# A change to a kernel

A Trainium2 kernel in raw Bass. Each change is traced through the code before it is run; then its result is given, and at the end why.

## The inputs

The reference program's inputs, by name, type and shape:

~~~text
x: float32 [4096, 128]
adj: float32 [4096, 4096]
L0_gnn_W: float32 [128, 128]
L0_gnn_b: float32 [128]
L1_gnn_gat_W: float32 [3, 128, 128]
L1_gnn_gat_a: float32 [3, 256, 1]
L1_gnn_edge_Wih: float32 [384, 128]
L1_gnn_edge_Whh: float32 [384, 128]
L1_gnn_edge_bih: float32 [384]
L1_gnn_edge_bhh: float32 [384]
L1_gnn_node_Wih: float32 [384, 128]
L1_gnn_node_Whh: float32 [384, 128]
L1_gnn_node_bih: float32 [384]
L1_gnn_node_bhh: float32 [384]
L2_gnn_W: float32 [128, 128]
L2_gnn_bias: float32 [128]
L2_gnn_b: float32 [1]
L3_gnn_evals: float32 [4096]
L3_gnn_t: float32 [1]
~~~

## The kernel

This version passes the check below. Parts that the changes do not touch are left out, as marked.

~~~python
from contextlib import ExitStack, contextmanager
import concourse.bass as bass
from concourse import mybir
ALU = mybir.AluOpType
ACT = mybir.ActivationFunctionType
F32 = mybir.dt.float32
BF16 = mybir.dt.bfloat16
I32 = mybir.dt.int32
AX_X = mybir.AxisListType.X
P = 128
N = 4096
D = 128
NT = N // P
HEADS = 3
RING = 4
# ... lines 16 to 18 left out
CH = 1024
TPC = CH // P
NCH = N // CH
# ... lines 22 to 39 left out
def build(nc, t_in, out):
    with ExitStack() as ctx:
# ... lines 42 to 69 left out
        adj, adjT, adjC = t_in["adj"], t_in["adjT_blk"], t_in["adj_cols"]
# ... lines 71 to 133 left out
        with ExitStack() as c01:
# ... lines 135 to 245 left out
            s_blk = [sem(f"blk0_in{i}") for i in range(RING)]
            s_agg, s_ev, s_c = sem("agg0_psum"), sem("agg0_read"), sem("chain0b")
            s_c2, s_ta, s_fa = sem("chain0c"), sem("root0b_in"), sem("root0b_out")
            with nc.Block() as block:
                @block.sync
                def _(sp):
                    def load(t, u, r):
                        wait_from(sp, s_agg, t - RING + 1)
                        sp.dma_start(ring[u][:, :], adjT[t]).then_inc(s_blk[u], 16)
                    tiles(sp, load, RING)
                @block.tensor
                def _(pe):
                    def aggregate(t, u, r):
                        pe.wait_ge(s_blk[u], r * 16 + 16)
# ... lines 260 to 399 left out
        with c1:
            with ca:
# ... lines 402 to 406 left out
                s_blk = [sem(f"blk1_in{i}") for i in range(RING)]
# ... lines 408 to 415 left out
                with ExitStack() as cp:
# ... lines 417 to 424 left out
                    with nc.Block() as block:
                        @block.sync
                        def _(sp):
# ... lines 428 to 430 left out
                            for i in range(RING):
                                sp.dma_start(ring[i][:, :], adjT[i]).then_inc(s_blk[i], 16)
# ... lines 433 to 474 left out
                with cl:
# ... lines 476 to 483 left out
                    with nc.Block() as block:
                        @block.sync
                        def _(sp):
                            def load(t, u, r, signed):
# ... lines 488 to 491 left out
                                sp.dma_start(ring[u][:, :], adjT[t]).then_inc(s_blk[u], 16)
                            either_way(sp, load)
                        @block.vector
                        def _(dve):
                            def masks(t, u, r, signed):
                                dve.wait_ge(s_blk[u], r * 16 + 16)
# ... lines 498 to 508 left out
                        def _(pe):
                            def sums(t, u, r, signed):
                                pe.wait_ge(s_blk[u], r * 16 + 16)
# ... lines 512 to 567 left out
                                        link(nc.vector.tensor_tensor(rem[:, h * NT:(h + 1) * NT],
                                                                     rem[:, h * NT:(h + 1) * NT],
                                                                     p3[:, :, KROWS * h + k], ALU.subtract))
                            nc.vector.tensor_copy(rem[:, 0:1], rem[:, 0:1]).then_inc(s_e, 1)
                        @block.tensor
                        def _(pe):
                            pe.wait_ge(s_e, 1)
                            nc.tensor.transpose(ps[0:HEADS * NT, 6, 0:P], esc[:, 0:HEADS * NT], ident[:, :])
                            nc.tensor.transpose(ps[0:HEADS * NT, 6, P:2 * P], esc[:, HEADS * NT:], ident[:, :])\
                                .then_inc(s_row, 1)
                            for q in range(NT // 4):
                                if q >= 2:
                                    pe.wait_ge(s_pe_, q - 1)
                                for k in range(4):
                                    t = 4 * q + k
                                    last = nc.tensor.transpose(
                                        ps[:, q % 2, :].bitcast(BF16)[:, k * P:(k + 1) * P], pcol[:, t * P:(t + 1) * P],
                                        identb[:, :])
                                last.then_inc(s_pt, 1)
                        @block.scalar
                        def _(act):
                            act.wait_ge(s_row, 1)
                            nc.scalar.copy(e_rows[0:HEADS * NT, 0:2 * P], ps[0:HEADS * NT, 6, 0:2 * P]).then_inc(s_ec, 1)
                            nc.scalar.activation(e_rows[0:HEADS * NT, 2 * P:3 * P], ps[0:HEADS * NT, 6, 0:P], ACT.Copy,
                                                 scale=-1.0).then_inc(s_ec, 1)
                            act.wait_ge(s_ec, 2)
                            for s in range(3):
                                act.dma_start(e_dram[s * HEADS:(s + 1) * HEADS, :].rearrange("h (t p) -> (h t) p", p=P),
                                              e_rows[0:HEADS * NT, s * P:(s + 1) * P]).then_inc(s_wr, 16)
                            for q in range(NT // 4):
                                act.wait_ge(s_pt, q + 1)
                                nc.scalar.copy(prow[:, q * 512:(q + 1) * 512],
                                               ps[:, q % 2, :].bitcast(BF16)[:, 0:512]).then_inc(s_pe_, 1)
                            act.wait_ge(s_wr, 48)
                with ExitStack() as cg:
                    own = gru_buffers(cg, "edge")
                    wih, whh = sb("edge_wih", [P, 384], c=cg), sb("edge_whh", [P, 384], c=cg)
                    braw, bias = sb("edge_braw", [P, 768], c=cg), sb("edge_bias", [P, 512], c=cg)
                    s_row = sem("gat_row_in")
                    s_in, s_b, s_dn = sem("edge_in"), sem("edge_bias_ready"), sem("edge_out")
                    s_fin, pe_f, act_f, dve_f = gru(ns, x, x, ns, wih, whh, bias, diag, own, "edge")
                    with nc.Block() as block:
                        @block.sync
                        def _(sp):
                            sp.dma_start(wih[:, :], t_in["edge_WihT"]).then_inc(s_in, 16)
                            sp.dma_start(whh[:, :], t_in["edge_WhhT"]).then_inc(s_in, 16)
                            sp.dma_start(braw[:, :], t_in["edge_b"].broadcast_to([P, 768])).then_inc(s_in, 16)
                            s_ebc = sem("e_rows_in")
                            for h in range(HEADS):
                                sp.dma_start(ebc[:, h * N:(h + 1) * N],
                                             e_dram[2 * HEADS + h:2 * HEADS + h + 1, :]
                                             .broadcast_to([P, N])).then_inc(s_ebc, 16)
                            for c in range(NCH):
                                sp.dma_start(row[:, c * CH:(c + 1) * CH],
                                             adj[0:P, c * CH:(c + 1) * CH]).then_inc(s_row, 16)
                            for q in range(NT // 4):
                                sp.wait_ge(s_fin, 7 * (q + 1))
                                sp.dma_start(edge_dram[:, q * 512:(q + 1) * 512],
                                             ns[:, q * 512:(q + 1) * 512]).then_inc(s_dn, 16)
                            sp.wait_ge(s_ebc, 16 * HEADS)
                            sp.wait_ge(s_dn, 16 * NT // 4)
                        @block.tensor
                        def _(pe):
                            pe.wait_ge(s_in, 48)
                            pe_f(pe)
                        @block.scalar
                        def _(act):
                            act_f(act)
                        @block.vector
                        def _(dve):
                            dve.wait_ge(s_in, 48)
                            gru_bias(dve, Chain(dve, s_b), braw, bias)
                            dve_f(dve)
            SLOTS, EXPD, WGT, LAG = 6, 3, 3, 5
            with ExitStack() as cl:
                blk = [sb(f"at{i}", [P, N], c=cl) for i in range(2)]
                score = sb("score", [P, SLOTS * CH], c=cl)
                maskT = [sb(f"maskT{i}", [P, N], BF16, c=cl) for i in range(2)]
                expd = [sb(f"expd{i}", [P, CH], c=cl) for i in range(EXPD)]
                wgt = [sb(f"wgt{i}", [P, CH], c=cl) for i in range(WGT)]
# ... lines 648 to 654 stand in the diff
                nmax = [stats[:, 3 * Q + i * HEADS:3 * Q + (i + 1) * HEADS] for i in range(2)]
                iden = [stats[:, 3 * Q + (2 + i) * HEADS:3 * Q + (3 + i) * HEADS] for i in range(2)]
                nbig = moments[:, :].bitcast(BF16)
                nrem = stats[:, 3 * Q + 4 * HEADS:3 * Q + 5 * HEADS]
                s_mask, s_top, s_nm, s_den = [sem(f"gat_{k}") for k in (
                    "mask_steps", "max", "negmax", "den")]
                s_blk = [sem(f"gat_blk_in{i}") for i in range(2)]
                s_part, s_mcol, s_mtr, s_mrow, s_lt, s_x, s_r, s_b, s_num = [sem(f"gat_{k}") for k in (
                    "part_steps", "mcol", "mcol_T", "mrow", "mask", "exponent", "expd", "weighted", "summed")]
                s_e, s_es = sem("gat_es_steps"), sem("gat_es")
                s_eout = [sem(f"gat_es_out{i}") for i in range(2)]
                s_dz, s_rz, s_inv = sem("gat_diag_cleared"), sem("gat_row_diag_cleared"), sem("gat_inverse_steps")
                s_id2, s_init = sem("gat_init"), sem("gat_mcol_init")
                def blocks(eng, body, start=0):
                    for t in range(start, 2):
                        body(t, t, 2)
                    with eng.Fori(1, NT // 2 - 1) as r:
                        body(r * 2, 0, 2)
                        body(r * 2 + 1, 1, 2)
                    body(NT - 2, 0, 1)
                    body(NT - 1, 1, 0)
                with nc.Block() as block:
                    @block.sync
                    def _(sp):
                        with only_if_signed(sp, False):
                            def rows(t):
                                for c in range(NCH):
                                    wait_from(sp, s_top, t * Q - NCH + c + 1)
                                    sp.dma_start(row[:, c * CH:(c + 1) * CH],
                                                 adj[bass.ts(t, P), c * CH:(c + 1) * CH]).then_inc(s_row, 16)
# ... lines 685 to 693 stand in the diff
                                    rows(t + 1)
                                sp.wait_ge(s_b, (t - 1) * Q)
                                sp.dma_start(blk[u][:, :], adjT[t]).then_inc(s_blk[u], 16)
                                store(t - 2, u)
                            blocks(sp, load, start=2)
                            for u in range(2):
                                store(NT - 2 + u, u)
                            for u in range(2):
                                sp.wait_ge(s_eout[u], 16 * NT // 2)
                    @block.vector
                    def _(dve):
                        with only_if_signed(dve, False):
                            def row_diagonal(t):
                                dve.wait_ge(s_row, (t + 1) * 16 * NCH)
                                d = row[:, bass.ts(t, P)]
                                nc.vector.tensor_tensor(d, d, offdiag[:, :], ALU.mult).then_inc(s_rz, 1)
                            def row_mask(t, c):
                                if c == 0:
                                    dve.wait_ge(s_rz, t + 1)
                                piece = row[:, c * CH:(c + 1) * CH]
                                nc.vector.tensor_scalar(piece, piece, 0.0, BIG, ALU.is_equal,
                                                        ALU.mult).then_inc(s_mask, 1)
                            def row_piece(t, u, k):
                                h, c = k // NCH, k % NCH
                                slot = k % SLOTS
                                nc.vector.tensor_tensor_reduce(score[:, slot * CH:(slot + 1) * CH],
                                                               row[:, c * CH:(c + 1) * CH],
                                                               ebc[:, h * N + c * CH:h * N + (c + 1) * CH], 1.0, BIG / 2,
                                                               ALU.add, ALU.min, mx[:, k:k + 1]).then_inc(s_top, 1)
                                if c < NCH - 1:
                                    return
                                dve.wait_ge(s_top, t * Q + k + 1)
                                nc.vector.tensor_reduce(nmax[u][:, h:h + 1], mx[:, h * NCH:(h + 1) * NCH], AX_X,
                                                        ALU.min).then_inc(s_nm, 1)
                            def slot_free(t, k):
                                wait_from(dve, s_den, t * Q + k + 1 - SLOTS)
                            def max_step(t, u, n):
                                if n == 0:
                                    dve.wait_ge(s_nm, (t + 1) * HEADS)
                                    wait_from(dve, s_mtr, t)
                                else:
                                    dve.wait_ge(s_part, t * 4 + n)
                                src, k = nmax[u] if n < 2 else nrem, n // 2
                                part = mcol[:, PARTS + k:PARTS + k + 2 * (P + KROWS) + 1:P + KROWS]
                                if n % 2 == 0:
                                    nc.vector.tensor_copy(part, src[:, :]).then_inc(s_part if n < 4 else s_mcol, 1)
                                else:
                                    nc.vector.tensor_tensor(nrem[:, :], src[:, :], part, ALU.subtract).then_inc(s_part, 1)
                            def clear_diagonal(t, u, r16):
                                dve.wait_ge(s_blk[u], r16)
                                d = blk[u][:, bass.ts(t, P)]
                                nc.vector.tensor_tensor(d, d, offdiag[:, :], ALU.mult).then_inc(s_dz, 1)
                            def weigh(t, u, q):
                                c = q % NCH
                                if q == 0:
                                    dve.wait_ge(s_dz, t + 1)
                                dve.wait_ge(s_r, t * Q + q + 1)
                                wait_from(dve, s_num, t * Q + q + 1 - WGT)
                                nc.vector.tensor_tensor(wgt[q % WGT][:, :], expd[q % EXPD][:, :], blk[u][:, c * CH:(c + 1) * CH],
                                                        ALU.mult).then_inc(s_b, 1)
                            def inverse_step(t, u, n):
                                if n == 0:
                                    dve.wait_ge(s_den, (t + 1) * Q)
                                    wait_from(dve, s_es, t - 1)
                                    nc.vector.tensor_reduce(iden[u][:, :], den[u].rearrange("p (h c) -> p h c", c=NCH), AX_X,
                                                            ALU.add).then_inc(s_inv, 1)
                                    return
                                dve.wait_ge(s_inv, t * 3 + n)
                                if n == 1:
                                    nc.vector.tensor_scalar(iden[u][:, :], iden[u][:, :], 1e-30, float(HEADS),
                                                            ALU.max, ALU.mult).then_inc(s_inv, 1)
                                else:
                                    nc.vector.reciprocal(iden[u][:, :], iden[u][:, :]).then_inc(s_inv, 1)
                            def combine_step(t, u, h):
                                a = ps[:, 4 + u, h * D:(h + 1) * D]
                                if h == 0:
                                    dve.wait_ge(s_inv, t * 3 + 3)
                                    dve.wait_ge(s_num, (t + 1) * Q)
                                    if not (isinstance(t, int) and t < 2):
                                        dve.wait_ge(s_eout[u], (t - u) * 8)
                                    ins = nc.vector.tensor_scalar(es[u][:, :], a, iden[u][:, 0:1], None, ALU.mult)
                                else:
                                    dve.wait_ge(s_e, t * 2 + h)
                                    ins = nc.vector.scalar_tensor_tensor(out=es[u][:, :], in0=a, scalar=iden[u][:, h:h + 1],
                                                                         in1=es[u][:, :], op0=ALU.mult, op1=ALU.add)
                                ins.then_inc(s_e if h < HEADS - 1 else s_es, 1)
                            nc.vector.tensor_scalar(nbig[:, :], identb[:, :], -BIG, None, ALU.mult).then_inc(s_id2, 1)
                            nc.vector.memset(mcol[:, :], 0.0).then_inc(s_id2, 1)
                            dve.wait_ge(s_id2, 2)
                            for h in range(HEADS):
                                for k in range(PARTS):
                                    at = h * P + h * KROWS + k
                                    last = nc.vector.memset(mcol[:, at:at + 1], 1.0)
                            last.then_inc(s_init, 1)
                            dve.wait_ge(s_init, 1)
                            for t in range(2):
                                row_diagonal(t)
                                for k in range(Q):
                                    if k < NCH:
                                        row_mask(t, k)
                                        dve.wait_ge(s_mask, t * NCH + k + 1)
                                    slot_free(t, k)
                                    row_piece(t, t, k)
                                for n in range(5):
                                    max_step(t, t, n)
                                if t == 0:
                                    clear_diagonal(0, 0, 16)
# ... lines 801 to 807 stand in the diff
                                        dve.wait_ge(s_mask, (t + 2) * NCH + pieces[0] + 1)
                                    for k in pieces:
# ... lines 810 to 823 stand in the diff
                                        clear_diagonal(t + 1, 1 - u, (t + 1 - (1 - u)) * 8 + 16)
                                    if 4 <= q < 4 + HEADS and later:
                                        combine_step(t - 1, 1 - u, q - 4)
                                    if 1 <= q < 4 and not later:
                                        inverse_step(0, 0, q - 1)
                                    if 7 <= q < 10 and left:
                                        inverse_step(t + 1, 1 - u, q - 7)
                                if not left:
                                    for h in range(HEADS):
                                        combine_step(t, u, h)
                            blocks(dve, body)
                    @block.tensor
                    def _(pe):
                        with only_if_signed(pe, False):
                            def exponents(t, u, q):
                                h, c = q // NCH, q % NCH
                                wait_from(pe, s_r, t * Q + q - 1)
                                if q == 0:
                                    pe.wait_ge(s_mrow, t + 1)
                                if h == 0:
                                    pe.wait_ge(s_lt, t * NCH + c + 1)
                                for b in range(CH // 512):
                                    bank = 2 * (q % 2) + b
                                    nc.tensor.matmul(ps[:, bank, :], nbig[:, :],
                                                     maskT[u][:, c * CH + b * 512:c * CH + (b + 1) * 512],
                                                     start=True, stop=False, skip_group_check=True)
                                    for k in range(4):
                                        j = c * TPC + b * 4 + k
                                        last = nc.tensor.matmul(ps[:, bank, k * P:(k + 1) * P], prow[:, j * P:(j + 1) * P],
                                                                mrow[u][:, h * P:(h + 1) * P], start=False, stop=True,
                                                                skip_group_check=True)
                                last.then_inc(s_x, 1)
                            def weighted_sum(t, u, q):
                                h, c = q // NCH, q % NCH
                                pe.wait_ge(s_b, t * Q + q + 1)
                                if q == 0:
                                    wait_from(pe, s_es, t - 1)
                                for k in range(TPC):
                                    j = c * TPC + k
                                    last = nc.tensor.matmul(ps[:, 4 + u, h * D:(h + 1) * D],
                                                            wgt[q % WGT][:, k * P:(k + 1) * P],
                                                            hW[:, (j * HEADS + h) * D:(j * HEADS + h + 1) * D],
                                                            start=(j == 0), stop=(j == NT - 1))
                                last.then_inc(s_num, 1)
                            def turn_max(t):
                                pe.wait_ge(s_mcol, t + 1)
                                wait_from(pe, s_mrow, t)
                                for h in range(HEADS):
                                    last = nc.tensor.transpose(ps[:, 6, :].bitcast(BF16)[:, h * P:(h + 1) * P],
                                                               mcol[:, h * P:(h + 1) * P], identb[:, :])
                                last.then_inc(s_mtr, 1)
                            pe.wait_ge(s_init, 1)
                            turn_max(0)
                            exponents(0, 0, 0)
                            exponents(0, 0, 1)
                            def body(t, u, left):
                                for q in range(Q):
                                    if q + 2 < Q:
                                        exponents(t, u, q + 2)
                                    elif left:
                                        exponents(t + 1, 1 - u, q + 2 - Q)
                                    weighted_sum(t, u, q)
                                    if q == 3 and left:
                                        turn_max(t + 1)
                            blocks(pe, body)
                    @block.scalar
                    def _(act):
                        with only_if_signed(act, False):
                            def row_sum(t, u, k):
                                slot = k % SLOTS
                                act.wait_ge(s_nm, t * HEADS + k // NCH + 1)
                                if k == 0:
                                    wait_from(act, s_inv, (t - 1) * 3)
                                piece = score[:, slot * CH:(slot + 1) * CH]
                                nc.scalar.activation(piece, piece, ACT.Exp, scale=-1.0, bias=nmax[u][:, k // NCH:k // NCH + 1],
                                                     accum_out=den[u][:, k:k + 1]).then_inc(s_den, 1)
                            def mask_chunk(t, u, c):
                                if c == 0:
                                    act.wait_ge(s_dz, t + 1)
                                    wait_from(act, s_x, (t - 1) * Q)
                                nc.scalar.activation(maskT[u][:, c * CH:(c + 1) * CH], blk[u][:, c * CH:(c + 1) * CH],
# ... lines 905 to 908 left out
                            def body(t, u, left):
                                for q in range(Q):
# ... lines 911 to 914 left out
                                    if q < LAG:
                                        if left and not (isinstance(t, int) and t == 0):
                                            row_sum(t + 1, 1 - u, q + Q - LAG)
                                    elif left == 2:
                                        row_sum(t + 2, u, q - LAG)
                                    if q == 4 and left:
                                        max_row(t + 1, 1 - u)
                                    if 6 <= q < 6 + NCH and left:
                                        mask_chunk(t + 1, 1 - u, q - 6)
                            for t in range(2):
                                for k in range(Q):
                                    row_sum(t, t, k)
                                if t == 0:
                                    max_row(0, 0)
                                    for c in range(NCH):
                                        mask_chunk(0, 0, c)
                            blocks(act, body)
            with ExitStack() as cl:
                blk, score, wgt = [sb(f"signed_{k}", [P, N], c=cl) for k in ("blk", "score", "wgt")]
# ... lines 934 to 951 left out
                with nc.Block() as block:
                    @block.sync
                    def _(sp):
                        def load(t):
                            wait_from(sp, s_wt, t * HEADS)
                            sp.dma_start(row[:, :], adj[bass.ts(t, P), :]).then_inc(s_adj, 16)
                            sp.dma_start(blk[:, :], adjT[t]).then_inc(s_adj, 16)
# ... lines 959 to 991 left out
                    def _(dve):
                        def body(t):
# ... lines 994 to 999 left out
                            for m in (row, blk):
                                d = m[:, bass.ts(t, P)]
                                link(nc.vector.tensor_tensor(d, d, offdiag[:, :], ALU.mult))
                            s3, b3 = [m[:, :].rearrange("p (j i) -> p j i", i=P) for m in (score, blk)]
                            for h in range(HEADS):
# ... lines 1005 to 1027 left out
                                link(nc.vector.tensor_scalar(qb[:, :], blk[:, :], 0.0, -BIG, ALU.is_equal, ALU.mult))
                                nc.vector.tensor_tensor(score[:, :], score[:, :], qb[:, :], ALU.add).then_inc(s_w, 1)
                                dve.wait_ge(s_ex, t * HEADS + h + 1)
                                nc.vector.tensor_tensor(wgt[:, :], score[:, :], blk[:, :], ALU.mult).then_inc(s_wt, 1)
# ... lines 1032 to 1052 left out
        with ExitStack() as c2:
# ... lines 1054 to 1087 left out
            with ExitStack() as cl:
# ... lines 1089 to 1094 left out
                blk = [sb(f"blk2_{i}", [P, N], c=cl) for i in range(RING)]
# ... lines 1096 to 1099 left out
                s_blk = [sem(f"cos_blk_in{i}") for i in range(RING)]
                s_w, s_c, s_ta, s_fa, s_xh, s_xo, s_tr, s_ev = [sem(f"cos_{k}") for k in (
                    "w_in", "chain", "root_in", "root_out", "xhat_even", "xhat_odd", "tr", "ev")]
                with nc.Block() as block:
                    @block.sync
                    def _(sp):
                        sp.dma_start(w2[:, :], t_in["W2T"]).then_inc(s_w, 16)
                        sp.dma_start(b2b[:, :], t_in["bias2"].broadcast_to([P, D])).then_inc(s_w, 16)
                        for i in range(RING):
                            sp.dma_start(blk[i][:, :], adjT[i]).then_inc(s_blk[i], 16)
# ... lines 1110 to 1143 left out
                Q = NCH
# ... lines 1145 to 1152 left out
                with nc.Block() as block:
                    @block.sync
                    def _(sp):
                        def load(t, u, last):
# ... lines 1157 to 1159 left out
                            sp.dma_start(blk[u][:, :], adjT[t]).then_inc(s_blk[u], 16)
# ... lines 1161 to 1211 left out
                    def _(dve):
# ... lines 1213 to 1218 left out
                        def body(t, u, last):
                            for q in range(Q):
                                if q == 0:
                                    dve.wait_ge(s_blk[u], (t - u) * (16 // RING) + 16)
                                dve.wait_ge(s_r, t * Q + q + 1)
                                wait_from(dve, s_num, t * Q + q - 1)
                                nc.vector.tensor_tensor(wgt[q % 2][:, :], expd[q % 2][:, :],
                                                        blk[u][:, q * CH:(q + 1) * CH], ALU.mult).then_inc(s_b, 1)
# ... lines 1227 to 1234 left out
                with nc.Block() as block:
                    @block.sync
                    def _(sp):
                        for i in range(RING):
                            sp.dma_start(blk[i][:, :], adjC[i]).then_inc(heat_in[0][i], 16)
# ... lines 1240 to 1273 left out
                spec, ring = xhT, blk
# ... lines 1275 to 1280 left out
                with nc.Block() as block:
                    @block.sync
                    def _(sp):
# ... lines 1284 to 1289 left out
                        def rows(t, u, r):
# ... lines 1291 to 1294 left out
                            sp.dma_start(ring[u][:, :], adjT[t]).then_inc(heat_in[1][u], 16)
# ... lines 1296 to 1343 left out
def layouts(inp):
    import numpy as np
    adj = np.ascontiguousarray(inp["adj"])
    blk = adj.reshape(NT, P, NT, P)
    f = np.ascontiguousarray
    return {
        "x": f(inp["x"]),
        "adj": adj,
        "adjT_blk": f(blk.transpose(0, 3, 2, 1)).reshape(NT, P, N),
        "adj_cols": f(blk.transpose(2, 1, 0, 3)).reshape(NT, P, N),
# ... lines 1354 to 1386 left out
~~~

## The check

Each version is built for the chip and then run in the instruction-level simulator with its race detector on. The run must end, and the outputs must be finite and agree with the reference within bounds. A version can fail by a data race, a semaphore race, a deadlock, NaN or inf, wrong values, a read of memory that it has not written, or a refusal by the build. The simulator fills memory that was never written with NaN and refuses most reads of bytes that still belong to an earlier tile. The race detector takes semaphore waits and drains, with what follows from them, as order. Queue order serves between TensorE's matmuls and transposes, except in the row-tile case below; on another engine it does not order a compute instruction's write after an earlier compute instruction's read, whatever the distance. It also counts as data races, when nothing orders them, two engines on one PSUM bank and 32-partition quadrant, reads included; two matmuls from different row tiles of one tiling mode into one bank and quadrant; and two Pool instructions in which different Q7 cores both read or both write the same 16 partitions, the cores being counted from each operand's start partition. A wait on an engine's compute instruction covers its earlier compute instructions. Most reads of SBUF or PSUM bytes last written under another tensor's name are refused, padding included.

## Change 1, to the kernel above

~~~diff
--- before.py
+++ after.py
@@ -648,7 +648,6 @@
                 mcol = sb("mcol", [P, HEADS * P], BF16, c=cl)
                 mrow = [sb(f"mrow{i}", [P, HEADS * P], BF16, c=cl) for i in range(2)]
                 Q = HEADS * NCH
-                PIECES = [[], [], [0], [1], [2], [3], [4], [5, 6], [7], [8], [9, 10], [11]]
                 es = [col[:, i * D:(i + 1) * D] for i in range(2)]
                 den = [stats[:, i * Q:(i + 1) * Q] for i in range(2)]
                 mx = stats[:, 2 * Q:3 * Q]
@@ -685,9 +684,9 @@
                             def store(t, u):
                                 sp.wait_ge(s_es, t + 1)
                                 sp.dma_start(sup_dram[:, bass.ts(t, P)], es[u][:, :]).then_inc(s_eout[u], 16)
-                            for u in range(2):
-                                sp.dma_start(blk[u][:, :], adjT[u]).then_inc(s_blk[u], 16)
+                            sp.dma_start(blk[0][:, :], adjT[0]).then_inc(s_blk[0], 16)
                             rows(1)
+                            sp.dma_start(blk[1][:, :], adjT[1]).then_inc(s_blk[1], 16)
                             rows(2)
                             def load(t, u, left):
                                 if left:
@@ -801,7 +800,7 @@
                             def body(t, u, left):
                                 later = not (isinstance(t, int) and t == 0)
                                 for q in range(Q):
-                                    pieces = PIECES[q]
+                                    pieces = {0: [], Q - 4: [Q - 5, Q - 4]}.get(q, [q - 1 if q < Q - 4 else q])
                                     if left < 2:
                                         pieces = []
                                     if pieces and pieces[0] < NCH:
@@ -810,14 +809,16 @@
                                         slot_free(t + 2, k)
                                     weigh(t, u, q)
                                     split = left and later
-                                    if q < 3 and split:
-                                        max_step(t + 1, 1 - u, 2 * q)
-                                    if q == 1 and left == 2:
+                                    if q == 0 and split:
+                                        max_step(t + 1, 1 - u, 0)
+                                    if q == 0 and left == 2:
                                         row_diagonal(t + 2)
-                                    if 1 <= q <= NCH and left == 2:
-                                        row_mask(t + 2, q - 1)
                                     if q < 2 and split:
                                         max_step(t + 1, 1 - u, 2 * q + 1)
+                                    if q < NCH and left == 2:
+                                        row_mask(t + 2, q)
+                                    if q < 2 and split:
+                                        max_step(t + 1, 1 - u, 2 * q + 2)
                                     for k in pieces:
                                         row_piece(t + 2, u, k)
                                     if q == 4 and left:
~~~

### Trace

1. The hunks in order.
   - The constant `PIECES` is removed.
   - On SP, the load of `blk[1]` (`s_blk[1]`) moves from before `rows(1)` to after it.
   - `pieces` is computed from q. This touches `score` slots, `mx`, `s_top`, `s_nm`, and the waits on `s_mask` and `s_den`.
   - `max_step` n=0..4 moves to q=0 and q=1 (`mcol`, `nmax`, `nrem`, `s_part`, `s_mcol`).
   - `row_diagonal` moves from q=1 to q=0, and `row_mask(t+2, c)` moves from q=c+1 to q=c (`row`, `s_rz`, `s_mask`).

2. The new piece list. Q = 3·4 = 12, so the dict keys are 0 and 8. q=0 gives []; q=1..7 give [0]..[6]; q=8 gives [7, 8]; q=9, 10, 11 give [9], [10], [11]. All twelve k appear once and ascending, so `s_top` for tile t+2 still climbs in k order. Printed uses of `PIECES` are confined to the replaced line; the left-out ACT lines cannot be checked for another.

3. Are the masks ready for the earlier pieces? At q=1..4, `pieces[0]` is q-1 < 4 and the wait is `s_mask >= (t+2)*4 + q`. `row_mask(t+2, q-1)` is issued one step earlier and raises `s_mask` to (t+2)*4 + q. At body 0 the prologue has left 8; q=0 makes 9, and q=1 waits for 9. At q=4 the wait is 12, and `row_mask(2,3)` at q=3 supplies it. Pieces 4..11 read chunks already waited for. The wait precedes the read each time.

4. `row_diagonal(t+2)` at q=0, then `row_mask(t+2,0)` in the same step. `row_mask` with c=0 does `dve.wait_ge(s_rz, t + 1)` with its own t, so it waits for the diagonal write; chunks 1..3 come behind that wait. `row_diagonal` waits `s_row >= (t+3)*64`.
   Can SP be behind DVE in a cycle? Body 0 needs rows(2), whose last chunk waits for `s_top` 24, reached in the prologue. Body 1 needs rows(3), the first act of `load(2)`, waiting for `s_top` 33..36, all from body 0. Body 2 needs rows(4) in `load(3)`; before it `load(2)` finishes `store(0)`, which waits `s_es >= 1`, from `combine_step` at body 1, q=6. In general rows(t+2) needs `s_es` = t-1 (body t-1, q=6) and `s_top` = (t+2)*12 (body t-1, q=11). All precede body t, so DVE may stall on the DMA but nothing is circular. At t=29, rows(31) belongs to `load(30)`, whose left is 1, so it is issued.

5. Overwriting `row`: rows(t+2) chunk c waits `s_top >= (t+2)*12 - 4 + c + 1`, which is k=8+c of tile t+1, the last reader of chunk c. The ascending order of step 2 keeps this count meaningful.

6. Score slots. `slot_free(t+2,k)` waits for `row_sum` six pieces earlier. ACT runs `row_sum(t+1, q+7)` at q<5 and `row_sum(t+2, q-5)` at q>=5.
   - DVE q=1, k=0 needs (t+1, 6): ACT body t-1, q=11.
   - q=2..6, k=1..5 need (t+1, 7..11): ACT q=0..4. For body 0 the ACT prologue did them.
   - q=7, k=6 needs (t+2, 0): ACT q=5, which waits for `s_nm` from k=3, now DVE q=4.
   - q=8, k=7 and 8 need (t+2, 1) and (t+2, 2): ACT q=6 and 7.
   - q=9 needs (t+2, 3): ACT q=8, head 0 only.
   - q=10, k=10 needs (t+2, 4): ACT q=9, which waits for head 1's `s_nm`, from k=7 at DVE q=8.
   - q=11 needs (t+2, 5): ACT q=10.

   Could ACT at those q be waiting for a later DVE step? The expd lines are left out. PE issues exponents(q+2) ahead of weighted_sum(q), and by the list above DVE at q stalls for a slot before `weigh(t,q)` only on ACT q-1 or earlier. ACT's printed waits there are `s_dz` (DVE q=4, needed from ACT q=6) and `s_inv` at `row_sum(t+2,0)`. For body 0 that is `s_inv >= 3`, made at DVE q=3, while DVE first needs the result at q=7. For later t it was made in body t-1, q=9. The edges all point backwards.

7. The `max_step` order. At q=0: n=0, `row_diagonal`, n=1, `row_mask`, n=2. At q=1: n=3, `row_mask`, n=4. The order stays 0,1,2,3,4. Each n>=1 waits `s_part >= T*4 + n` for tile T=t+1; n=0..3 each add one and n=4 raises `s_mcol`. n=0 waits `s_nm >= (t+2)*3`, finished at body t-1, q=11, and `s_mtr >= t+1`, from `turn_max(t)` at PE body t-1, q=3. Tile 1 is done in the prologue, and `later` keeps body 0 from repeating it. At t=30, left=1 and `split` is true, so tile 31 gets its five steps. PE's `turn_max` at q=3 finds `s_mcol` sooner than before.

8. Is `mx` or `nmax` overwritten too early now that k=0 comes at q=1? `mx` of tile t+1 is last read by the reduce that raises `s_nm` to (t+2)*3, waited for by n=0 at q=0; in body 0 the prologue's `max_step(1, 1, 0)` waited for 6. `nmax[u]` is rewritten at q=4; ACT's readers for tile t ended by `s_den` (t+1)*12, below the (t+2)*12-5 waited for at q=1, and DVE's reads by n=0 and n=1 were waited for through `s_part`. These waits (or, for DVE's own reads, an explicit drain) are needed, since the race detector does not take queue order as ordering a compute instruction's write after an earlier read; here they are present.

9. The SP move. `blk[1]` now waits behind rows(1), hence `s_top` 9..12. Tile 0 of the prologue needs only `row`, and `clear_diagonal(0,0,16)` needs `blk[0]`, still loaded first. The first printed use of `blk[1]` is `clear_diagonal(1)` at body 0, q=4, waiting 16 on `s_blk[1]`. Its load needs only prologue progress. `blk[0]` and `blk[1]` keep separate semaphores, so counts are unchanged.

10. Weighing it: no operand, shape or buffer is new, only order. The riskiest access is `row_piece` k=0 at q=1, over freshly masked `row` and a reused score slot; the `s_mask` and `s_den` waits before `weigh` close it. The tightest cycle, k=7 and 8 at q=8 against ACT q=6 and 7, runs backwards only. The forecast is a pass, with left-out ACT lines the remaining doubt.

Verdict before the run: it passes the check (chance of passing: 90 in 100).

### Result

The version passed the check.

## Why change 1 passed

A near version deadlocked:

~~~text
DeadlockException: Deadlock detected!
simulate(): machine quiescent with 40 timeline(s) still parked — deadlock:
  core 0 I-12068: parked on SemWait { wait: SyncWait { sync_type: semaphore, id: 141, ant_name: Some("gat_max"), wait_mode: sem_ge_reg, wait_value: None, wait_reg: Some("SP_tmp_4146") }, receive_overhead_ns: 0 }
  core 0 I-4393: parked on SemWait { wait: SyncWait { sync_type: semaphore, id: 140, ant_name: Some("gat_mask_steps"), wait_mode: sem_ge_imm, wait_value: Some(9), wait_reg: None }, receive_overhead_ns: 11 }
[cut]
~~~

From that version to this one (the hunks that bear on the fault; 3 others are left out):

~~~diff
--- before.py
+++ after.py
@@ -811,12 +810,14 @@
                                     weigh(t, u, q)
                                     split = left and later
-                                    if q < 3 and split:
-                                        max_step(t + 1, 1 - u, 2 * q)
-                                    if q == 1 and left == 2:
+                                    if q == 0 and split:
+                                        max_step(t + 1, 1 - u, 0)
+                                    if q == 0 and left == 2:
                                         row_diagonal(t + 2)
-                                    if 1 <= q <= NCH and left == 2:
-                                        row_mask(t + 2, q - 1)
                                     if q < 2 and split:
                                         max_step(t + 1, 1 - u, 2 * q + 1)
+                                    if q < NCH and left == 2:
+                                        row_mask(t + 2, q)
+                                    if q < 2 and split:
+                                        max_step(t + 1, 1 - u, 2 * q + 2)
                                     for k in pieces:
                                         row_piece(t + 2, u, k)
~~~

The tightest place is mask before piece inside `body`. At q=1 to 4 the in-order Vector queue first runs `dve.wait_ge(s_mask, (t + 2) * NCH + pieces[0] + 1)`, then `weigh`, then any row and mask steps, then `row_piece`. With k=0 at q=1, body 0 waits for 8+0+1 = 9, while the prologue's two tiles left `s_mask` at 8. Here `row_mask(t + 2, q)` runs under `q < NCH`, so chunk 0 is masked at q=0 and makes 9 before the wait is reached. At q=2, 3 and 4 the waits of 10, 11 and 12 are met the same way.

The near version had `if 1 <= q <= NCH and left == 2:` with `row_mask(t + 2, q - 1)`, so chunk 0 was masked at q=1. Its piece lines are not printed, but a wait for 9 that never ends puts k=0 no later than q=1. The only instruction that could make 9 then stood behind the wait for 9 on the same queue. The message prints exactly `gat_mask_steps`, wait value 9. The `gat_max` wait through `SP_tmp_4146` is likely SP in `rows(3)`, whose first chunk needs 33 while `s_top` stands at 24. In the kernel before the change, k=0 stood at q=2, one step after its mask.

The rule comes from the code: a queue cannot pass its own wait to reach the increment that satisfies it.

On a chip. No chip run of this version is shown, and a pass in the simulator leaves that open.

The trace in hindsight. The forecast was right. Step 3 decided it: prologue count 8, q=0 makes 9, and q=1 waits for 9, which is the value in the near version's message. One statement is incomplete: step 6's list of ACT's printed waits leaves out `s_x` in `mask_chunk`, which for tile t+1 waits for t*12, raised by exponents that PE issues in body t-1 or earlier, so that edge points backwards too. Step 6's slot lags and Exp positions recount correctly, but its claim that the edges all point backwards rested also on left-out `expd` lines; the pass shows no deadlock there in the simulator. Step 2 left open another use of `PIECES` in left-out Scalar lines; the successful build and run settle that nothing there needed it. Step 4's check that SP's row loads form no cycle with the Vector loop is borne out as well.

To carry over. When a software-pipelined loop moves a consumer a step earlier, recount its wait at the first trip and check that the increment meeting it is issued before that wait on the same queue, not later in the same step.
